# A change to a kernel

A Trainium2 kernel in raw Bass. Each change is traced through the code before it is run; then its result is given, and at the end why.

## The inputs

The reference program's inputs, by name, type and shape:

~~~text
x: float32 [50000, 160]
src: int32 [25000]
dst: int32 [25000]
edge_attr_10: float32 [25000, 10]
edge_attr_16: float32 [25000, 16]
edge_attr_4: float32 [25000, 4]
edge_attr_8: float32 [25000, 8]
node_vec1: float32 [50000, 1]
node_vec1_n2: float32 [50000, 1]
node_vec1_n3: float32 [50000, 1]
L0_gnn_W_sc_s: float32 [64, 64]
L0_gnn_W_sc_v: float32 [32, 32]
L0_gnn_W1_s: float32 [64, 64]
L0_gnn_W1_v: float32 [32, 32]
L0_gnn_W2_s: float32 [96, 64]
L0_gnn_W2_v: float32 [96, 32]
L0_gnn_W3: float32 [96, 1]
L0_gnn_fcW1: float32 [8, 64]
L0_gnn_fcW2: float32 [64, 192]
L1_gnn_W_si0: float32 [64, 64]
L1_gnn_W_si1: float32 [32, 32]
L1_gnn_W_l1_0: float32 [64, 64]
L1_gnn_W_l1_1: float32 [32, 32]
L1_gnn_W_l2_00: float32 [64, 64]
L1_gnn_W_l2_10: float32 [32, 64]
L1_gnn_W_l2_01: float32 [64, 32]
L1_gnn_W_l2_11: float32 [32, 32]
L1_gnn_W_fc1: float32 [10, 100]
L1_gnn_W_fc2: float32 [100, 192]
L2_gnn_Wfc1: float32 [16, 64]
L2_gnn_Wfc2: float32 [64, 192]
L2_gnn_Wsc0: float32 [64, 64]
L2_gnn_Wsc1: float32 [32, 32]
L2_gnn_Wl1_0: float32 [64, 64]
L2_gnn_Wl1_1: float32 [32, 32]
L2_gnn_Wl2_s: float32 [96, 64]
L2_gnn_Wl2_v: float32 [96, 32]
L2_gnn_Wa: float32 [96, 1]
L3_gnn_Ws_sc_a: float32 [64, 64]
L3_gnn_Wv_sc_a: float32 [32, 32]
L3_gnn_Ws_sc_c: float32 [64, 64]
L3_gnn_Wv_sc_c: float32 [32, 32]
L3_gnn_Ws_l1_a: float32 [64, 64]
L3_gnn_Wv_l1_a: float32 [32, 32]
L3_gnn_Ws_l1_c: float32 [64, 64]
L3_gnn_Wv_l1_c: float32 [32, 32]
L3_gnn_W_fc1: float32 [10, 100]
L3_gnn_W_fc2: float32 [100, 192]
L3_gnn_Ws_l2_a: float32 [96, 96]
L3_gnn_Wv_l2_a: float32 [96, 96]
L3_gnn_Ws_l2_c: float32 [96, 96]
L3_gnn_Wv_l2_c: float32 [96, 96]
L3_gnn_Ws_l3: float32 [96, 64]
L3_gnn_Wv_l3: float32 [96, 32]
~~~

## The kernel

This version passes the check below. Parts that the changes do not touch are left out, as marked.

~~~python
import numpy as np
import concourse.bass as bass
from concourse import mybir
from contextlib import ExitStack
N_NODES, N_EDGES = 50000, 25000
S, V = 64, 32
F = S + 3 * V
XW = F + 4
CH = 128
P = 128
BT = 4
NBLK = 100
NP = NBLK * BT * P
NPAIR = 98
NT = 2 * NPAIR
EP = NT * P
EA = 38
RING = 8
TRING = 4
SQRT_LAG = [2, 2, 2, 3]
APPLY_LAG = [4, 3, 3, 4]
STORE_LAG = [5, 4, 4, 5]
A_LEAD = [5, 2, 2, 2]
QUAD = 4
NRING = 8
X_EARLY = 4
OUT_LAG = 7
# ... lines 28 to 34 stand in the diff
W2C = T1 + 4 * V
W2C3 = 2 * (S + V + 4 * V)
# ... lines 37 to 40 left out
FAR = 262144.0
# ... lines 42 to 44 left out
SORT_COLS = 784
# ... lines 46 to 63 left out
    dict(fc1='L0_gnn_fcW1', fc2='L0_gnn_fcW2', s=['L0_gnn_W1_s'], v=['L0_gnn_W1_v'], cs=['L0_gnn_W_sc_s'],
         cv=['L0_gnn_W_sc_v'], l2s=['L0_gnn_W2_s'], l2v=['L0_gnn_W2_v'], ex='L0_gnn_W3'),
    dict(fc1='L1_gnn_W_fc1', fc2='L1_gnn_W_fc2', s=['L1_gnn_W_l1_0'], v=['L1_gnn_W_l1_1'], cs=['L1_gnn_W_si0'],
         cv=['L1_gnn_W_si1'], l2s=['L1_gnn_W_l2_00', 'L1_gnn_W_l2_10'], l2v=['L1_gnn_W_l2_01', 'L1_gnn_W_l2_11'],
         ex=None),
    dict(fc1='L2_gnn_Wfc1', fc2='L2_gnn_Wfc2', s=['L2_gnn_Wl1_0'], v=['L2_gnn_Wl1_1'], cs=['L2_gnn_Wsc0'],
         cv=['L2_gnn_Wsc1'], l2s=['L2_gnn_Wl2_s'], l2v=['L2_gnn_Wl2_v'], ex='L2_gnn_Wa'),
    dict(fc1='L3_gnn_W_fc1', fc2='L3_gnn_W_fc2', s=['L3_gnn_Ws_l1_a', 'L3_gnn_Ws_l1_c'],
         v=['L3_gnn_Wv_l1_a', 'L3_gnn_Wv_l1_c'], cs=['L3_gnn_Ws_sc_a', 'L3_gnn_Ws_sc_c'],
         cv=['L3_gnn_Wv_sc_a', 'L3_gnn_Wv_sc_c'], l2s=None, l2v=None, ex=None),
]
PACKED = [L["hid"] == 64 for L in LAYERS]
FC1C = [P if PACKED[l] else 2 * P for l in range(4)]
FC2C = [384 if PACKED[l] else 192 for l in range(4)]
WAT, WCOLS = [], 0
for l, L in enumerate(LAYERS):
    at = {}
    for key, width in (('fc1', FC1C[l]), ('fc2', FC2C[l]), ('w1', W1C * L["groups"])):
        at[key] = WCOLS
# ... lines 83 to 88 left out
def laid_out(w):
# ... lines 90 to 92 left out
    for l, L in enumerate(LAYERS):
        n, at, G = NAMES[l], WAT[l], L["groups"]
# ... lines 95 to 101 left out
        for key, tiles, of_s, of_v, width in (('w1', 2, 's', 'v', W1C), ('sc', BT, 'cs', 'cv', SCC)):
            for g in range(G):
                o = at[key] + width * g
                for t in range(tiles):
                    for piece in range(F // V):
                        row = t * F + V * piece
                        col = o + t * F + (S if row >= 4 * CH else 0)
                        if piece < 2:
                            block, of = slice(0, S), w[n[of_s][g]][V * piece:V * piece + V]
                        else:
                            block, of = slice(V * piece, V * piece + V), w[n[of_v][g]]
# ... lines 113 to 128 left out
def back(k, turn, lag, ring=RING):
    return (k - lag) % ring, turn + (k - lag) // ring
def steps(eng, first, last, steady, body, ring=RING):
# ... lines 132 to 139 left out
def within(q, lo, hi):
    return lo <= q < hi if isinstance(q, int) else True
def wait(eng, sem, value):
    if isinstance(value, int) and value <= 0:
        return
    eng.wait_ge(sem, value)
# ... lines 146 to 152 stand in the diff
        def sb(name, shape, dt=f32):
            return ctx.enter_context(nc.sbuf_tensor(name, shape, dt))
        def sem(name):
            return ctx.enter_context(nc.semaphore(name))
        def sems(name, n):
            return [sem(f"{name}{i}") for i in range(n)]
        xtab = [nodes] + [nc.dram_tensor(f"x_after_{l}", (NP, F), f32, kind="Internal").ap() for l in range(3)]
        agg = nc.dram_tensor("aggregates", (NP, AW), f32, kind="Internal").ap()
# ... lines 161 to 171 stand in the diff
        dst_marks = sb("dst_marks", [P, NPAIR, 2, 4])
        dst_count = sb("dst_count", [P, NPAIR, 2])
        ident = sb("ident", [P, P])
        ones = sb("ones", [P, 1])
        eps = sb("eps", [P, 1])
        half_pi = sb("half_pi", [P, 1])
        weights = sb("weights", [P, WCOLS])
# ... lines 179 to 181 left out
        fc1, fc2, w1 = ([weights[:, WAT[l][key]:WAT[l][key] + n(l)] for l in range(4)] for key, n in (
# ... lines 183 to 185 left out
        meta = sb("meta", [P, RING, MW])
        xg = sb("xg", [P, XGR, XC])
        nT = sb("nT", [P, 2, 5 * P])
        xT = nT[:, :, 0:3 * P]
# ... lines 190 to 202 stand in the diff
        an = arena[:, 0:n1].rearrange("p (r t c) -> p r t c", r=NRING, t=BT)
# ... lines 204 to 210 stand in the diff
        std = sb("std", [P, NRING, BT])
        newton = sb("newton", [P, 2, BT])
        rstd = sb("rstd", [P, NRING, BT])
# ... lines 214 to 218 left out
        def part(a, n, rows=NPAIR):
            return arena[0:rows, a:a + n]
# ... lines 221 to 231 left out
        dst1 = part(3028, 256)
        src1 = part(3284, 256)
        prv1 = part(3540, 256)
# ... lines 235 to 258 stand in the diff
        passed = {e: passed_any for e in ("sp", "gp", "pe", "dve", "act")}
        filled = sem("filled")
# ... lines 261 to 269 left out
        rows_in, attr_in0, weights_in, gates_in = sem("rows_in"), sem("attr_in0"), sem("weights_in"), sem("gates_in")
        ident_ready = sem("ident_ready")
# ... lines 272 to 282 stand in the diff
        marks_in, index_ready, count_chain, dst_ready = sems("marks_in", XGR), sem("index_ready"), sem("count_chain"), sem("dst_ready")
        extra_gated, tot_summed = sem("extra_gated"), sem("tot_summed")
        meta_in, ea_in = sems("meta_in", RING), sems("ea_in", XGR)
        gathered, spread = sems("gathered", RING), sems("spread", RING)
        turned, turned_out = sem("turned"), sem("turned_out")
# ... lines 288 to 296 stand in the diff
        nturned, nturned_out, sc_ready = sem("nturned"), sem("nturned_out"), sem("sc_ready")
        abs_ready, first_added, attr_copied = sem("abs_ready"), sem("first_added"), sem("attr_copied")
# ... lines 299 to 311 left out
        def edge_count(l, q):
            return q + (l * NPAIR + 1)
# ... lines 314 to 330 left out
        def _(sp):
# ... lines 332 to 336 left out
            sp.dma_start(pairs1, pair_rows(rec_pairs)).then_inc(rows_in, 16)
# ... lines 338 to 351 stand in the diff
                    if within(q, 0, NPAIR):
                        pair = q if isinstance(q, int) else sp.snap(q)
                        ea = rec_attr.rearrange("(q t p) c -> p q t c", t=2, p=P)
                        if l or within(q, RING, NPAIR):
                            wait(sp, spread[k], slot_count(l, k, turn - 1) * 32)
# ... lines 357 to 359 left out
                        wait(sp, turned, edge_count(l, q - XGR))
                        alone(sp, passed["sp"])
                        sp.dma_start(xg[:, k % XGR, EA_AT:XC].rearrange("p (t c) -> p t c", t=2)[:, :, 0:L["rad"]],
# ... lines 363 to 369 stand in the diff
                else:
                    sp.wait_ge(sc_ready, 2 * NBLK * l)
                sp.dma_start(sc[l], self_rows[:, WAT[l]['sc']:WAT[l]['sc'] + SCC * L["groups"]]).then_inc(sc_in, 16)
# ... lines 373 to 380 left out
                def row_load(b, k):
                    at = b if isinstance(b, int) else sp.snap(b)
                    sp.dma_start(xn[:, place(k)], xrows[bass.ds(at, 1)].rearrange("o p c -> (o p) c")).then_inc(x_in[k], 16)
# ... lines 384 to 388 left out
                for k in range(X_EARLY):
# ... lines 390 to 398 stand in the diff
                        wait(sp, x_added, b + ({0: 1, 3: NBLK + 1}[l] - NRING) if not isinstance(b, int) or b >= NRING else 0)
                    elif not isinstance(b, int) or b >= NRING:
                        wait(sp, sc_ready, 2 * (b + (l * NBLK + 1 - NRING)))
                    alone(sp, passed["sp"])
                    sp.dma_start(an[:, k].rearrange("p t c -> p (t c)"),
                                 arows[bass.ds(at, 1)].rearrange("o p c -> (o p) c")).then_inc(a_in[k], 16)
                def node_loads(b, k, turn):
# ... lines 406 to 408 left out
                    if l == 3 and within(b, OUT_LAG, NBLK + OUT_LAG):
                        kk, tt = back(k, turn, OUT_LAG, NRING)
# ... lines 411 to 415 left out
                        sp.dma_start(out_rows[bass.ds(done, 1)].rearrange("o p c -> (o p) c"), xn[:, place(kk)]).then_inc(stored[kk], 16)
# ... lines 417 to 428 left out
        def _(gp):
            gp.memset(ident[:, :], 0.0).then_inc(ident_ready, 1)
# ... lines 431 to 439 left out
            with gp.If(unsorted > 0):
                gp.iota(sort_a.bitcast(i32), pattern=[[1, SORT_COLS]], base=0, channel_multiplier=0).then_inc(iota_ready, 1)
                gp.iota(sort_s[:, 0:1].bitcast(i32), pattern=[[0, 1]], base=0, channel_multiplier=1).then_inc(iota_ready, 1)
# ... lines 443 to 449 stand in the diff
                    gp.dma_start(sort_pair, pairs[bass.ds(t * P, P), :]).then_inc(sort_io, 16)
                    gp.dma_start(sort_attr, eattr[bass.ds(t * P, P), :]).then_inc(sort_io, 16)
# ... lines 452 to 460 left out
            gp.engine_nop().then_inc(records_ready, 1)
            gp.wait_ge(meta_ready, 1)
            for l in range(4):
                def edge_moves(q, k, turn):
                    if within(q, 0, NPAIR):
                        gp.wait_ge(meta_in[k], slot_count(l, k, turn) * 16)
                        wait(gp, turned, edge_count(l, q - XGR))
                        if l == 0:
                            wait(gp, y_ready, edge_count(l, q - XGR))
# ... lines 470 to 476 left out
                    if within(q, 6, NPAIR + 6):
                        kk, tt = back(k, turn, 6)
# ... lines 479 to 562 left out
                def gate_and_add(b, k, turn):
# ... lines 564 to 579 left out
                    row = an[:, k, :, 2:AW]
# ... lines 581 to 588 left out
                def add_both(b, k, turn):
                    kk, tt = back(k, turn, 1, NRING)
# ... lines 591 to 596 left out
                    if within(b, 1, NBLK + 1):
# ... lines 598 to 604 left out
                        gp.tensor_tensor(x[:, 2:4], x[:, 2:4], second[:, kk % XGR, 2:4], ALU.add).then_inc(second_added, 1)
# ... lines 606 to 616 left out
        def _(pe):
            pe.wait_ge(ident_ready, 2)
            pe.wait_ge(viol_ready, 1)
            nc.tensor.matmul(bank[0][0:1, 0:1], viol, ones[0:NPAIR, 0:1], start=True, stop=True).then_inc(viol_summed, 1)
            for t in range(2):
                last = nc.tensor.transpose(bank[1][:, t * NPAIR:(t + 1) * NPAIR], dst0[:, t * P:(t + 1) * P],
                                           ident[0:NPAIR, 0:NPAIR])
            last.then_inc(cols_turned, 1)
            pe.wait_ge(fields_ready, 1)
# ... lines 626 to 639 stand in the diff
                last = nc.tensor.transpose(bank[6][0:96, 96 * j:96 * j + 96], raw[0:96, o + 96 * j:o + 96 * j + 96],
                                           ident[0:96, 0:96])
            last.then_inc(l2_done, 1)
            pe.wait_ge(l2_copied, 1)
            for g in range(2):
# ... lines 645 to 647 left out
                for c, row, first, end in V_BLOCKS:
                    v = strip + P + MF + first - row
# ... lines 650 to 655 stand in the diff
                L = LAYERS[l]
# ... lines 657 to 659 left out
                def edge_products(q, k, turn):
                    k2 = k % 2
                    given, made = within(q, 0, NPAIR), within(q, 1, NPAIR + 1)
                    sent, mapped = within(q, 3, NPAIR + 3), within(q, 4, NPAIR + 4)
                    if given:
                        pe.wait_ge(gathered[k], slot_count(l, k, turn) * 32)
                        pe.wait_ge(ea_in[k % XGR], given_count(l, k, turn) * 16)
                        wait(pe, turned_out, edge_count(l, q - 1))
                        for c in range(3):
# ... lines 669 to 692 stand in the diff
                            rows_of = lambda a, e: w2[l][:, a:e]
                            first = T1
                        else:
                            if t == 0:
                                wait(pe, tot_out[1], edge_count(l, q - 5))
                            else:
                                pe.wait_ge(tot_out[0], edge_count(l, q - 4))
                            part_of = lambda a, e: by_group(tb[t][:, 0:AW3])[:, :, a:e]
# ... lines 701 to 709 stand in the diff
                    if made:
                        k1 = (k - 1) % 2
                        pe.wait_ge(h_act, edge_count(l, q - 1))
                        wait(pe, wy_ready, edge_count(l, q - 2))
# ... lines 714 to 721 left out
                        if G == 1:
                            wait(pe, f_free, edge_count(l, q - 2))
# ... lines 724 to 727 left out
                        else:
                            wait(pe, f_summed, q - 1)
# ... lines 730 to 748 left out
                def node_products(b, k, turn):
                    kk, tt = back(k, turn, 1, NRING)
                    has_new, has_old = within(b, 0, NBLK), within(b, 1, NBLK + 1)
                    if has_new:
                        to = two_banks[k % 2]
# ... lines 754 to 812 left out
        def _(act):
# ... lines 814 to 820 left out
            for run in range(Z_FIRST):
                wait(act, zeroed[run % Z_OPEN], 16 * (run // Z_OPEN))
                clear(run)
            act.wait_ge(meta_ready, 1)
            act.wait_ge(weights_ready, 1)
            for l in range(4):
# ... lines 827 to 829 left out
                def edge_copies(q, k, turn):
                    k2 = k % 2
# ... lines 832 to 835 left out
                    if within(q, 0, NPAIR):
# ... lines 837 to 848 stand in the diff
                        if t == 0 and (l or within(q, 8, NPAIR + 8)):
                            wait(act, spread[k], slot_count(l, k, turn - 1) * 32)
                        if l < 2:
                            last = nc.scalar.activation(tot[:, kk % TRING, t, 0:AW], tb[t][:, 0:AW], ACT.Copy)
                        elif l == 2:
                            nc.scalar.activation(of_extra[:, t:t + 1], tb[t][:, 0:1], ACT.Copy,
                                                 scale=meta[:, kk, 18 + 3 * t:19 + 3 * t]).then_inc(extra_gated, 1)
# ... lines 856 to 883 left out
                def sines(b, k):
                    four = slice(k, k + QUAD)
# ... lines 886 to 893 left out
                def node_copies(b, k, turn):
                    if l < 3 and within(b, STORE_LAG[l], NBLK + STORE_LAG[l]):
                        kk, tt = back(k, turn, STORE_LAG[l], NRING)
# ... lines 897 to 910 left out
                    if l == 3 and within(b, 1, NBLK + 1):
                        kk, tt = back(k, turn, 1, NRING)
# ... lines 913 to 922 left out
                    if l and within(b, SQRT_LAG[l], NBLK + SQRT_LAG[l]):
                        kk, tt = back(k, turn, SQRT_LAG[l], NRING)
                        act.wait_ge(mv_ready, node_count(l, b - SQRT_LAG[l]))
                        nc.scalar.activation(std[:, kk, :], mv[:, kk, :, 1], ACT.Sqrt, bias=eps[:, :]).then_inc(std_ready, 1)
                    if within(b, APPLY_LAG[l], NBLK + APPLY_LAG[l]):
                        kk, tt = back(k, turn, APPLY_LAG[l], NRING)
                        act.wait_ge(shift_ready, node_count(l, b - APPLY_LAG[l]))
                        for t in range(BT):
                            row = xn[:, place(kk), t * F:(t + 1) * F]
# ... lines 932 to 936 left out
        def _(dve):
            count = [0]
            def link(ins):
                count[0] += 1
                ins.then_inc(chain, 1)
                dve.wait_ge(chain, count[0])
            link(nc.vector.memset(prev0, -1))
            dve.engine_nop().then_inc(filled, 1)
            nc.vector.memset(blank, 0.0).then_inc(blank_ready, 1)
# ... lines 946 to 953 stand in the diff
            nc.vector.tensor_copy(prv0[:, 0:1], prev0[:, 1:2])
            link(nc.vector.tensor_copy(prv0[:, 1:256], pairs0.rearrange("q (e c) -> q e c", c=2)[:, 0:255, 1]))
            link(nc.vector.tensor_tensor(less0, dst0, prv0, ALU.is_lt))
            nc.vector.tensor_reduce(viol, less0, AX.X, ALU.max).then_inc(viol_ready, 1)
# ... lines 958 to 964 left out
            with dve.If(unsorted > 0):
                dve.wait_ge(iota_ready, 2)
                edge, rank, lesser, equal, start = (sort_s[:, c:c + 1] for c in (1, 2, 3, 4, 5))
                nc.vector.tensor_copy(sort_iota, sort_a.bitcast(i32)).then_inc(sort_chain, 1)
                nc.vector.tensor_copy(edge, sort_s[:, 0:1].bitcast(i32)).then_inc(sort_chain, 1)
# ... lines 970 to 974 left out
                with dve.Fori(0, NT) as t:
                    n = [0]
                    def then(ins, at):
                        ins.then_inc(sort_chain, 1)
                        dve.wait_ge(sort_chain, at)
                        alone(dve, passed["dve"])
                    b0 = t * per + 2
                    then(nc.vector.tensor_copy(sort_s[:, 6:7], dall[:, bass.ds(t, 1)]), b0 + 1)
                    then(nc.vector.memset(rank, 0.0), b0 + 2)
# ... lines 984 to 990 stand in the diff
                        then(nc.vector.scalar_tensor_tensor(out=sort_a, in0=sort_iota, scalar=start, in1=sort_b,
                                                            op0=ALU.is_lt, op1=ALU.mult), b1 + 4)
                        then(nc.vector.tensor_reduce(equal, sort_a, AX.X, ALU.add), b1 + 5)
# ... lines 994 to 997 left out
                    nc.vector.tensor_copy(sort_s[:, 8:9].bitcast(i32), rank).then_inc(pos_ready, 1)
# ... lines 999 to 1003 left out
            dve.engine_nop().then_inc(rows_blank, 1)
            dve.wait_ge(rows_in, 48)
            two = lambda ap: ap.rearrange("q (e c) -> q e c", c=2)
            nc.vector.tensor_copy(dst1, two(pairs1)[:, :, 1])
            nc.vector.tensor_copy(src1, two(pairs1)[:, :, 0])
# ... lines 1009 to 1042 stand in the diff
            in_place = lambda ap, c: scaled(ap, ap, c)
            for l, L in enumerate(LAYERS):
# ... lines 1045 to 1057 left out
            strips = l2_rows[0:MF, :].rearrange("p (g c) -> p g c", g=2)
            for j, at in ((0, 0), (1, P + MF)):
# ... lines 1060 to 1069 stand in the diff
                def scale_self():
                    dve.wait_ge(sc_in, 16 * (l + 1))
                    for g in range(G):
                        for t in range(BT):
# ... lines 1074 to 1076 left out
                            last = in_place(sc[l][:, s_end:s_end + 3 * V], L["scv"])
                    last.then_inc(sc_scaled, 1)
                def edge_vectors(q, k, turn):
# ... lines 1080 to 1122 stand in the diff
                    if G == 1:
                        dve.wait_ge(gathered[k], slot_count(l, k, turn) * 32)
                        wait(dve, msg_ready, edge_count(l, q - 1))
                        if l == 0:
                            pair = q if isinstance(q, int) else dve.snap(q)
                            nc.vector.tensor_copy(meta[:, k, 14:16], xg[:, k % XGR, 0:2])
                            nc.vector.tensor_copy(meta[:, k, 16:18], xg[:, k % XGR, 2 * XW - 4:2 * XW - 2]).then_inc(src_attr, 1)
# ... lines 1130 to 1136 left out
                    else:
                        y = sh
                        wait(dve, msg_ready, edge_count(l, q - 1))
# ... lines 1140 to 1159 left out
                    nc.vector.tensor_tensor(dprod[:, :, :, :], wy[:, k2, :, 1:4, S:96], fv, ALU.mult).then_inc(dprod_ready, 1)
# ... lines 1161 to 1164 left out
                    if G == 1:
                        last.then_inc(f_free, 1)
# ... lines 1167 to 1175 stand in the diff
                    base = b * 2 + 2 * l * NBLK
                    kk, tt = back(k, turn, 1, NRING)
                    ka = (k - 2) % NRING if k % 2 == 0 else 0
                    stt = nc.vector.scalar_tensor_tensor
# ... lines 1180 to 1184 left out
                    for n in range(3):
                        ops += [lambda: stt(out=a, in0=y, scalar=-0.5, in1=v, op0=ALU.mult, op1=ALU.mult),
                                lambda: nc.vector.tensor_tensor(c, a, y, ALU.mult),
                                lambda to=y if n < 2 else found: stt(out=to, in0=c, scalar=1.5, in1=y, op0=ALU.add, op1=ALU.mult)]
# ... lines 1189 to 1294 left out
                if l == 1:
                    dve.wait_ge(marks_kept, NPAIR)
                    done = [0]
                    def then(ins):
# ... lines 1299 to 1312 stand in the diff
                    then(nc.vector.reciprocal(dst_count[:, :, :], dst_count[:, :, :]))
                    then(nc.vector.tensor_tensor(dst_count[:, :, :], dst_count[:, :, :], dst_count[:, :, :], ALU.mult))
# ... lines 1315 to 1317 left out
                    dve.engine_nop().then_inc(dst_ready, 1)
def kernel(**inputs):
# ... lines 1320 to 1327 left out
    wide = np.concatenate([marks, np.zeros((N_NODES, 1), np.float32)], axis=1)
# ... lines 1329 to 1349 left out
~~~

## The check

Each version is built for the chip and then run in the instruction-level simulator with its race detector on. The run must end, and the outputs must be finite and agree with the reference within bounds. A version can fail by a data race, a semaphore race, a deadlock, NaN or inf, wrong values, a read of memory that it has not written, or a refusal by the build. The simulator fills memory that was never written with NaN and refuses most reads of bytes that still belong to an earlier tile.

## Change 1, to the kernel above

~~~diff
--- before.py
+++ after.py
@@ -28,7 +28,7 @@
 XGR = 4
 AW = 2 + F
 AW3 = 2 * F
-MW = 26
+MW = 24
 MF = 96
 MC = 4 * MF
 T1 = 2 + S + V
@@ -146,7 +146,7 @@
 def alone(eng, passed):
     eng.sem_inc(passed, 1)
 def build(nc, nodes, front, back_rows, gate_rows, pairs, first4, eattr, main, small, self_rows, mark_rows, out):
-    f32, i32 = mybir.dt.float32, mybir.dt.int32
+    f32, i32, bf16 = mybir.dt.float32, mybir.dt.int32, mybir.dt.bfloat16
     ALU, ACT, AX = mybir.AluOpType, mybir.ActivationFunctionType, mybir.AxisListType
     ctx = ExitStack()
     with ctx:
@@ -161,11 +161,11 @@
         rec_pairs = nc.dram_tensor("sorted_pairs", (EP, 2), i32, kind="Internal").ap()
         rec_attr = nc.dram_tensor("sorted_attr", (EP, EA), f32, kind="Internal").ap()
         rec_first4 = nc.dram_tensor("sorted_first4", (EP, 4), f32, kind="Internal").ap()
-        dst_row = nc.dram_tensor("sorted_dst", (1, EP), f32, kind="Internal").ap()
+        flag_row = nc.dram_tensor("run_flags", (1, EP), bf16, kind="Internal").ap()
         dst_row0 = nc.dram_tensor("given_dst", (1, EP), f32, kind="Internal").ap()
-        same_all = sb("same_all", [P, EP])
+        wide = sb("wide", [P, EP])
+        flags_all = wide[:, 0:EP // 2].bitcast(bf16)
         meta_all = sb("meta_all", [P, NPAIR, MW])
-        dst_col = sb("dst_col", [P, NPAIR, 2])
         dst_index = sb("dst_index", [P, NPAIR, 2], i32)
         index_ring = sb("index_ring", [P, XGR, 2], i32)
         mark_ring = sb("mark_ring", [P, XGR, 2, 4])
@@ -190,13 +190,12 @@
         yv = sb("yv", [P, 2, 2, 4])
         msg = sb("msg", [P, 2, 2, 4, MF])
         dprod = sb("dprod", [P, 2, 3, 32])
-        carry = sb("carry", [P, 4, 3])
         arena = sb("arena", [P, NRING * BT * (F + AW)])
-        o1, o2, o3, o4 = 512, 512 + 4 * 384, 512 + 4 * 384 + 4 * F, 512 + 4 * 384 + 4 * F + 4 * MC
+        o1, o2, o3, o4 = 512, 512 + 4 * 384, 512 + 4 * 384 + 4 * F, 512 + 4 * 384 + 4 * F + 2 * 3 * 2 * P
         hT = arena[:, 0:o1].rearrange("p (b c) -> p b c", b=2)
         wy = arena[:, o1:o2].rearrange("p (b t h c) -> p b t h c", b=2, t=2, h=4)
         fsum = arena[:, o2:o3].rearrange("p (b t c) -> p b t c", b=2, t=2)
-        aggT = arena[:, o3:o4].rearrange("p (b t h e) -> p b t h e", b=2, t=2, h=3)
+        aggT = arena[:, o3:o4].rearrange("p (b h e) -> p b h e", b=2, h=3)
         tot = arena[:, o4:o4 + TRING * 2 * (2 + AW3)].rearrange("p (r t c) -> p r t c", r=TRING, t=2)
         n1 = NRING * BT * AW
         n2 = n1 + NRING * BT * F
@@ -204,7 +203,7 @@
         xn = arena[:, n1:n2].rearrange("p (r c) -> p r c", r=NRING)
         place = lambda k: (k + NRING - X_EARLY) % NRING
         assert o4 + TRING * 2 * (2 + AW3) <= n1 + place(0) * BT * F
-        second = same_all[:, 0:XGR * BT * F].rearrange("p (r t c) -> p r t c", r=XGR, t=BT)
+        second = wide[:, EP // 2:EP // 2 + XGR * BT * F].rearrange("p (r t c) -> p r t c", r=XGR, t=BT)
         attr = sb("attr", [P, NRING, BT, 3])
         stats = sb("stats", [P, 2, BT, 6])
         mv = sb("mv", [P, NRING, BT, 2])
@@ -235,24 +234,23 @@
         nxt1 = part(3796, 1)
         same1 = part(3800, 256)
         idx1 = part(4056, 256)
-        goes_on = part(4312, 2)
-        comes_in = part(4314, 2)
-        one_run = part(4316, 2)
-        later1 = part(4320, 256)
+        flag1 = part(4312, P).bitcast(bf16)
+        later1 = part(7020, 256)
+        run1 = part(6200, 256)
+        count1 = part(6456, 256)
+        count_in = part(6712, 1)
         sort_iota = arena[:, 4580:4580 + SORT_COLS]
         sort_a = arena[:, 5364:5364 + SORT_COLS]
         sort_b = arena[:, 6148:6148 + SORT_COLS]
         sort_s = arena[:, 6932:6948]
         sort_pair = arena[:, 6948:6950].bitcast(i32)
         sort_attr = arena[:, 6952:6952 + EA]
-        attr_rows = same_all[0:NPAIR, 4096:4096 + 256 * 4]
+        attr_rows = wide[0:NPAIR, EP // 2:EP // 2 + 256 * 4]
         blank = arena[:, 7424:7424 + ZN]
         raw = nT[:, :, :].rearrange("p b c -> p (b c)")[:, 0:SMALL]
-        flags1 = part(6200, 4 * P).rearrange("q (f e) -> q f e", f=4)
+        count_last, count_whole, count_past = (part(6720 + NPAIR * n, NPAIR, 1) for n in range(3))
         L2_STRIP = P + 3 * MF
         l2_rows = arena[:, 5364:5364 + 2 * L2_STRIP]
-        count_last, count_run, count_in, count_on = (weights[0:1, n * NT:(n + 1) * NT] for n in range(4))
-        assert 4 * NT <= WAT[1]['fc1']
         two_banks = [ctx.enter_context(nc.psum_tensor(f"bank{i}", [P, 1024], f32)) for i in range(4)]
         bank = [two_banks[i // 2][:, (i % 2) * 512:(i % 2) * 512 + 512] for i in range(8)]
         passed_any = sem("passed")
@@ -272,11 +270,11 @@
         chain = sem("chain")
         fields_ready, cols_turned = sem("fields_ready"), sem("cols_turned")
         l2_done, l2_copied = sem("l2_done"), sem("l2_copied")
-        dst_out, dst_in, weights_ready, same_ready = sem("dst_out"), sem("dst_in"), sem("weights_ready"), sem("same_ready")
-        dst_in_first = sem("dst_in_first")
+        flags_out, flags_in, weights_ready = sem("flags_out"), sem("flags_in"), sem("weights_ready")
+        flags_in_first = sem("flags_in_first")
         meta_ready = sem("meta_ready")
-        CHAIN_DST = 7
-        counted, last_in = sem("counted"), sem("last_in")
+        CHAIN_FLAGS = 9
+        counts_ready, counts_turned = sem("counts_ready"), sem("counts_turned")
         blank_ready = sem("blank_ready")
         zeroed = sems("zeroed", Z_OPEN)
         marks_kept = sem("marks_kept")
@@ -288,9 +286,8 @@
         h_ready, h_act, f_ready, w_ready = sem("h_ready"), sem("h_act"), sem("f_ready"), sem("w_ready")
         y_ready, wy_ready, dprod_ready, msg_ready = sem("y_ready"), sem("wy_ready"), sem("dprod_ready"), sem("msg_ready")
         fa_out, f_summed, f_free = sem("fa_out"), sem("f_summed"), sem("f_free")
-        summed, summed_out = sems("summed", 2), sems("summed_out", 2)
+        msg_turned, scanned = sem("msg_turned"), sem("scanned")
         tot_ready, tot_out = sems("tot_ready", 2), sems("tot_out", 2)
-        carried, mended = sem("carried"), sems("mended", 2)
         half_done = sem("half_done")
         TRIG_OPS, ROOT_OPS = 7, 12
         x_in, a_in, stored = sems("x_in", NRING), sems("a_in", NRING), sems("stored", NRING)
@@ -338,14 +335,14 @@
             sp.dma_start(prev1[1:NPAIR, :], pair_rows(rec_pairs)[0:NPAIR - 1, 510:512]).then_inc(rows_in, 16)
             sp.dma_start(next1[0:NPAIR - 1, :], pair_rows(rec_pairs)[1:NPAIR, 0:2]).then_inc(rows_in, 16)
             sp.dma_start(attr_rows, pair_rows(rec_first4)).then_inc(attr_in0, 16)
-            sp.wait_ge(chain, CHAIN_DST)
-            sp.dma_start(dst_row.rearrange("o (q e) -> (o q) e", q=NPAIR), dst1).then_inc(dst_out, 16)
-            sp.wait_ge(dst_out, 16)
+            sp.wait_ge(chain, CHAIN_FLAGS)
+            sp.dma_start(flag_row.rearrange("o (q e) -> (o q) e", q=NPAIR), flag1).then_inc(flags_out, 16)
+            sp.wait_ge(flags_out, 16)
             piece = EP // 7
-            def bring_dst(c, landed):
-                sp.dma_start(same_all[:, c * piece:(c + 1) * piece], dst_row[:, c * piece:(c + 1) * piece].to_broadcast([P, piece]))\
+            def bring_flags(c, landed):
+                sp.dma_start(flags_all[:, c * piece:(c + 1) * piece], flag_row[:, c * piece:(c + 1) * piece].to_broadcast([P, piece]))\
                     .then_inc(landed, 16)
-            bring_dst(0, dst_in_first)
+            bring_flags(0, flags_in_first)
             for l in range(4):
                 L = LAYERS[l]
                 def edge_loads(q, k, turn):
@@ -363,7 +360,7 @@
                                      ea[:, bass.ds(pair, 1), :, L["at"]:L["at"] + L["rad"]]
                                      .rearrange("p o t c -> p (o t) c")).then_inc(ea_in[k % XGR], 16)
                         if l == 0 and isinstance(q, int) and RING - 1 <= q < RING + 5:
-                            bring_dst(1 + (q - (RING - 1)), dst_in)
+                            bring_flags(1 + (q - (RING - 1)), flags_in)
                 if l == 0:
                     sp.wait_ge(meta_ready, 1)
                     sp.wait_ge(attr_moved, 16)
@@ -390,9 +387,6 @@
                     row_load(k, k)
                 for k in range(RING):
                     sp.wait_ge(spread[k], 32 * slot_uses[k] * (l + 1))
-                if l == 1:
-                    sp.wait_ge(counted, NPAIR)
-                    sp.dma_start(count_last, dst_count[P - 1:P, :, :].rearrange("p q t -> p (q t)")).then_inc(last_in, 16)
                 def aggregate_load(b, k):
                     at = b if isinstance(b, int) else sp.snap(b)
                     if l in (0, 3):
@@ -443,7 +437,7 @@
                 gp.dma_start(dst_row0.rearrange("o (q e) -> (o q) e", q=NPAIR), dst0).then_inc(sort_dma, 16)
                 gp.wait_ge(sort_dma, 16)
                 gp.wait_ge(attr_moved, 16)
-                gp.dma_start(same_all[:, :].rearrange("p (a n) -> p a n", n=EP // 4),
+                gp.dma_start(wide[:, :].rearrange("p (a n) -> p a n", n=EP // 4),
                              dst_row0.rearrange("o (a n) -> o a n", n=EP // 4).to_broadcast([P, 4, EP // 4])).then_inc(bcast_in, 16)
                 gp.sem_inc(ranks_free, 1)
                 with gp.Fori(0, NT) as t:
@@ -626,14 +620,14 @@
             pe.wait_ge(attr_in0, 16)
             rows = attr_rows.rearrange("q (t e c) -> q t e c", t=2, c=4)
             cols = [f[:, t * P:(t + 1) * P] for f in (src1, idx1, dst1) for t in range(2)]
-            cols += [flags1[:, t, :] for t in range(2)]
             cols += [rows[:, t, :, c] for t in range(2) for c in range(4)]
-            cols += [flags1[:, 2 + t, :] for t in range(2)]
             for n, c in enumerate(cols):
                 o = (n % 4) * NPAIR
-                to = bank[2 + n // 4] if n < 16 else bank[0]
-                last = nc.tensor.transpose(to[:, o:o + NPAIR], c, ident[0:NPAIR, 0:NPAIR])
+                last = nc.tensor.transpose(bank[2 + n // 4][:, o:o + NPAIR], c, ident[0:NPAIR, 0:NPAIR])
             last.then_inc(cols_turned, 1)
+            pe.wait_ge(counts_ready, 1)
+            nc.tensor.transpose(bank[0][0:1, 0:NPAIR], count1[:, 255:256], ident[0:NPAIR, 0:NPAIR])
+            nc.tensor.transpose(bank[0][0:1, P:P + NPAIR], run1[:, 255:256], ident[0:NPAIR, 0:NPAIR]).then_inc(counts_turned, 1)
             o = L2_AT
             pe.wait_ge(weights_in, 32)
             for j in range(4):
@@ -650,6 +644,12 @@
                     last = nc.tensor.matmul(bank[7][:, at + S + V * c:at + S + V * (c + 1)], l2_rows[0:MF, v:v + P],
                                             raw[0:MF, o + 448:o + 480], start=True, stop=True)
             last.then_inc(l2_done, 1)
+            pe.wait_ge(counts_ready, 2)
+            nc.tensor.matmul(bank[0][0:NPAIR, 2 * P:2 * P + 1], count_past, ones[0:1, 0:1], start=True, stop=True).then_inc(counts_turned, 1)
+            pe.wait_ge(counts_ready, 3)
+            for t in range(2):
+                last = nc.tensor.transpose(bank[1][:, t * NPAIR:(t + 1) * NPAIR], count1[:, t * P:(t + 1) * P], ident[0:NPAIR, 0:NPAIR])
+            last.then_inc(counts_turned, 1)
             pe.wait_ge(weights_ready, 1)
             pe.wait_ge(meta_ready, 1)
             for l in range(4):
@@ -669,24 +669,16 @@
                             last = nc.tensor.transpose(bank[0][:, c * P:(c + 1) * P], xg[:, k % XGR, 4 + c * CH:4 + (c + 1) * CH], ident[:, :])
                         last.then_inc(turned, 1)
                     if sent:
-                        here = [((q - 3) * 2 + t) * P for t in range(2)]
-                        if not isinstance(q, int):
-                            here = [pe.snap(at) for at in here]
                         pe.wait_ge(msg_ready, edge_count(l, q - 3))
-                        if l == 0:
-                            pe.wait_ge(same_ready, (q - 2) * 2)
+                        wait(pe, scanned, edge_count(l, q - 4))
                         for t in range(2):
-                            wait(pe, summed_out[t], edge_count(l, q - 4))
-                            wait(pe, mended[t], edge_count(l, q - 4))
-                            alone(pe, passed["pe"])
                             words = msg[:, (k - 3) % 2, t].rearrange("p h f -> p (h f)")
                             for c in range(3):
-                                last = nc.tensor.matmul(bank[5 + t][:, c * P:(c + 1) * P], words[:, c * P:(c + 1) * P],
-                                                        same_all[:, bass.ds(here[t], P)], start=True, stop=True)
-                            last.then_inc(summed[t], 1)
+                                at = (c % 2) * 2 * P + t * P
+                                last = nc.tensor.transpose(bank[5 + c // 2][:, at:at + P], words[:, c * P:(c + 1) * P], ident[:, :])
+                        last.then_inc(msg_turned, 1)
                     def second_map(t):
-                        pe.wait_ge(summed_out[t], edge_count(l, q - 4))
-                        pe.wait_ge(mended[t], edge_count(l, q - 4))
+                        pe.wait_ge(scanned, edge_count(l, q - 4))
                         if G == 1:
                             wait(pe, tot_out[t], edge_count(l, q - 5))
                             part_of = lambda a, e: tb[t][:, a:e]
@@ -701,9 +693,9 @@
                             rows_of = lambda a, e: w2[l].rearrange("p (g c) -> p g c", g=2)[:, :, a:e]
                             first = S + V
                         mm = nc.tensor.matmul
-                        mm(part_of(0, first), aggT[:, k2, t, 0, :], rows_of(0, first), start=True, stop=False)
-                        mm(part_of(first, first + 2 * V), aggT[:, k2, t, 2, :], rows_of(first + 2 * V, first + 4 * V), start=False, stop=False)
-                        mm(part_of(first - V, first + V), aggT[:, k2, t, 1, :], rows_of(first, first + 2 * V), start=False, stop=True)\
+                        mm(part_of(0, first), aggT[:, k2, 0, t * P:(t + 1) * P], rows_of(0, first), start=True, stop=False)
+                        mm(part_of(first, first + 2 * V), aggT[:, k2, 2, t * P:(t + 1) * P], rows_of(first + 2 * V, first + 4 * V), start=False, stop=False)
+                        mm(part_of(first - V, first + V), aggT[:, k2, 1, t * P:(t + 1) * P], rows_of(first, first + 2 * V), start=False, stop=True)\
                             .then_inc(tot_ready[t], 1)
                     if mapped:
                         second_map(0)
@@ -837,12 +829,6 @@
                         act.wait_ge(turned, edge_count(l, q))
                         wait(act, f_ready, edge_count(l, q - 2))
                         nc.scalar.activation(xT[:, k2, :], bank[0][:, 0:3 * P], ACT.Copy).then_inc(turned_out, 1)
-                    if within(q, 3, NPAIR + 3):
-                        for t in range(2):
-                            act.wait_ge(summed[t], edge_count(l, q - 3))
-                            wait(act, tot_ready[t], edge_count(l, q - 5))
-                            sums = bank[5 + t][:, 0:MC].rearrange("p (h e) -> p h e", h=3)
-                            nc.scalar.activation(aggT[:, (k - 3) % 2, t, :, 1:P], sums[:, :, 1:P], ACT.Copy).then_inc(summed_out[t], 1)
                     def totals(t):
                         kk, tt = back(k, turn, 4)
                         act.wait_ge(tot_ready[t], edge_count(l, q - 4))
@@ -946,8 +932,8 @@
             nc.vector.memset(ones[:, :], 1.0)
             nc.vector.memset(half_pi[:, :], float(np.pi / 2))
             nc.vector.memset(eps[:, :], EPS)
-            nc.vector.memset(carry[:, :, :], 0.0)
             nc.vector.memset(xg[:, :, :], 0.0)
+            nc.vector.memset(meta_all[:, :, 4:6], 0.0)
             link(nc.vector.memset(meta_all[:, :, 14:MW], 0.0))
             dve.wait_ge(given_in, 32)
             nc.vector.tensor_copy(dst0, pairs0.rearrange("q (e c) -> q e c", c=2)[:, :, 1])
@@ -984,7 +970,7 @@
                     then(nc.vector.tensor_copy(start, edge), b0 + 3)
                     with dve.Fori(0, CH) as c:
                         b1 = t * per + c * 7 + 5
-                        cols = same_all[:, bass.ds(c * SORT_COLS, SORT_COLS)]
+                        cols = wide[:, bass.ds(c * SORT_COLS, SORT_COLS)]
                         then(nc.vector.tensor_scalar(sort_a, cols, sort_s[:, 6:7], None, ALU.is_lt), b1 + 1)
                         then(nc.vector.tensor_reduce(lesser, sort_a, AX.X, ALU.add), b1 + 2)
                         then(nc.vector.tensor_scalar(sort_b, cols, sort_s[:, 6:7], None, ALU.is_equal), b1 + 3)
@@ -1009,34 +995,27 @@
             nc.vector.tensor_copy(nxt1, next1[:, 1:2])
             nc.vector.tensor_copy(prv1[:, 0:1], prev1[:, 1:2])
             link(nc.vector.tensor_copy(prv1[:, 1:256], two(pairs1)[:, 0:255, 1]))
-            assert count[0] == CHAIN_DST
             link(nc.vector.tensor_tensor(same1, dst1, prv1, ALU.is_equal))
-            by_tile = lambda ap: ap.rearrange("q (t e) -> q t e", t=2)
-            nc.vector.tensor_tensor(goes_on[:, 0:1], dst1[:, P - 1:P], dst1[:, P:P + 1], ALU.is_equal)
-            nc.vector.tensor_tensor(goes_on[:, 1:2], dst1[:, 2 * P - 1:2 * P], nxt1, ALU.is_equal)
-            nc.vector.tensor_copy(comes_in, by_tile(same1)[:, :, 0])
-            link(nc.vector.tensor_tensor(one_run, by_tile(dst1)[:, :, 0], by_tile(dst1)[:, :, P - 1], ALU.is_equal))
-            nc.vector.memset(by_tile(same1)[:, :, 0], 0.0)
-            wide = lambda ap: ap[:, :, None].to_broadcast([NPAIR, 2, P])
-            nc.vector.tensor_copy(flags1[:, 0:2, :], wide(comes_in))
-            nc.vector.tensor_tensor(flags1[:, 2:4, :], wide(comes_in), wide(one_run), ALU.mult)
-            for t in range(2):
-                last = nc.vector.tensor_scalar(later1[:, t * P:(t + 1) * P], dst1[:, t * P:(t + 1) * P],
-                                               dst1[:, (t + 1) * P - 1:(t + 1) * P], goes_on[:, t:t + 1], ALU.is_equal, ALU.mult)
-            link(last)
-            link(nc.vector.tensor_tensor(same1, same1, later1, ALU.max))
-            link(nc.vector.scalar_tensor_tensor(out=idx1, in0=same1, scalar=FAR, in1=dst1, op0=ALU.mult, op1=ALU.add))
+            nc.vector.tensor_copy(flag1, same1)
+            nc.vector.tensor_copy(later1[:, 0:255], same1[:, 1:256])
+            link(nc.vector.tensor_tensor(later1[:, 255:256], dst1[:, 255:256], nxt1, ALU.is_equal))
+            assert count[0] == CHAIN_FLAGS
+            link(nc.vector.scalar_tensor_tensor(out=idx1, in0=later1, scalar=FAR, in1=dst1, op0=ALU.mult, op1=ALU.add))
             dve.engine_nop().then_inc(fields_ready, 1)
+            nc.vector.memset(count_past, 0.0)
+            link(nc.vector.memset(later1, 1.0))
+            link(nc.vector.tensor_tensor_scan(count1, same1, later1, 0.0, ALU.mult, ALU.add))
+            link(nc.vector.memset(later1, 0.0))
+            link(nc.vector.tensor_tensor_scan(run1, same1, later1, 1.0, ALU.mult, ALU.add))
+            dve.engine_nop().then_inc(counts_ready, 1)
             dve.wait_ge(cols_turned, 2)
             four = lambda b: b[:, 0:4 * NPAIR].rearrange("p (f q) -> p f q", f=4)
             by_field = lambda ap: ap.rearrange("p q f -> p f q")
             nc.vector.tensor_copy(by_field(meta_all[:, :, 0:4].bitcast(i32)), four(bank[2]))
-            nc.vector.tensor_copy(by_field(dst_col[:, :, :]), four(bank[3])[:, 0:2])
             nc.vector.tensor_copy(by_field(dst_index[:, :, :]), four(bank[3])[:, 0:2])
-            nc.vector.tensor_copy(by_field(meta_all[:, :, 4:6]), four(bank[3])[:, 2:4])
-            nc.vector.tensor_copy(by_field(meta_all[:, :, 24:26]), four(bank[0])[:, 0:2])
-            nc.vector.tensor_copy(by_field(meta_all[:, :, 6:10]), four(bank[4]))
-            link(nc.vector.tensor_copy(by_field(meta_all[:, :, 10:14]), four(bank[5])))
+            nc.vector.tensor_copy(by_field(meta_all[:, :, 6:8]), four(bank[3])[:, 2:4])
+            nc.vector.tensor_copy(by_field(meta_all[:, :, 8:12]), four(bank[4]))
+            link(nc.vector.tensor_copy(by_field(meta_all[:, :, 12:14]), four(bank[5])[:, 0:2]))
             dve.engine_nop().then_inc(meta_ready, 1)
             dve.wait_ge(weights_in, 32)
             scaled = lambda to, of, c: nc.vector.tensor_scalar(to, of, float(c), None, ALU.mult)
@@ -1060,10 +1039,22 @@
                 last = nc.vector.tensor_copy(strips[:, :, at:at + MF],
                                              bank[6][0:MF, 2 * j * MF:2 * (j + 1) * MF].rearrange("p (g c) -> p g c", g=2))
             last.then_inc(l2_copied, 1)
+            dve.wait_ge(counts_turned, 1)
+            nc.vector.tensor_copy(count_last, bank[0][0:1, 0:NPAIR])
+            link(nc.vector.tensor_copy(count_whole, bank[0][0:1, P:P + NPAIR]))
+            link(nc.vector.tensor_tensor_scan(count_past[:, 1:NPAIR], count_whole[:, 0:NPAIR - 1], count_last[:, 0:NPAIR - 1],
+                                              0.0, ALU.mult, ALU.add))
+            dve.engine_nop().then_inc(counts_ready, 1)
+            dve.wait_ge(counts_turned, 2)
+            link(nc.vector.tensor_copy(count_in, bank[0][0:NPAIR, 2 * P:2 * P + 1]))
+            link(nc.vector.scalar_tensor_tensor(out=count1, in0=run1, scalar=count_in, in1=count1, op0=ALU.mult, op1=ALU.add))
+            dve.engine_nop().then_inc(counts_ready, 1)
             dve.wait_ge(l2_done, 2)
             link(scaled(w2[3][:, :], bank[7][:, 0:W2C3], LAYERS[3]["conv"]))
+            dve.wait_ge(counts_turned, 3)
+            link(nc.vector.tensor_copy(dst_count[:, :, :].rearrange("p q t -> p t q"),
+                                       bank[1][:, 0:2 * NPAIR].rearrange("p (t q) -> p t q", t=2)))
             dve.engine_nop().then_inc(weights_ready, 1)
-            dflat = dst_col[:, :, :].rearrange("p q t -> p (q t)")
             for l in range(4):
                 L = LAYERS[l]
                 G = L["groups"]
@@ -1080,43 +1071,35 @@
                     k2 = k % 2
                     if isinstance(q, int) and q == 4:
                         scale_self()
-                    if l == 0 and within(q, 0, NPAIR):
-                        dve.wait_ge(dst_in_first, 16)
-                        if not isinstance(q, int) or q >= 14:
-                            dve.wait_ge(dst_in, 96)
-                        for t in range(2):
-                            tile = q * 2 + t
-                            cols = same_all[:, tile * P:(tile + 1) * P] if isinstance(q, int) else same_all[:, bass.ds(tile * P, P)]
-                            of = dflat[:, tile:tile + 1] if isinstance(q, int) else dflat[:, bass.ds(tile, 1)]
-                            nc.vector.tensor_scalar(cols, cols, of, None, ALU.is_equal).then_inc(same_ready, 1)
                     if l == 3 and within(q, 4, NPAIR + 4):
                         kk, tt = back(k, turn, 4)
                         dve.wait_ge(tot_out[1], edge_count(l, q - 4))
                         alone(dve, passed["dve"])
                         nc.vector.tensor_tensor(tot[:, kk % TRING, :, 2:AW], tot[:, kk % TRING, :, 2:AW],
                                                 tot[:, kk % TRING, :, AW:AW + F], ALU.add).then_inc(tot_summed, 1)
-                    if l == 1 and within(q, 0, NPAIR):
-                        pair = q if isinstance(q, int) else dve.snap(q)
-                        cols = same_all[:, q * (2 * P):(q + 1) * (2 * P)] if isinstance(q, int) else same_all[:, bass.ds(q * (2 * P), 2 * P)]
-                        nc.vector.tensor_reduce(dst_count[:, bass.ds(pair, 1), :].rearrange("p o t -> p (o t)"),
-                                                cols.rearrange("p (t e) -> p t e", t=2), AX.X, ALU.add).then_inc(counted, 1)
-                    def mend(t):
-                        kk, tt = back(k, turn, 2)
-                        dve.wait_ge(summed_out[t], edge_count(l, q - 2))
-                        wait(dve, tot_ready[t], edge_count(l, q - 4))
-                        wait(dve, carried, 2 * (q + l * NPAIR) - (4 - t))
+                    def running_sums():
+                        slot = k2
+                        dve.wait_ge(msg_turned, edge_count(l, q - 2))
+                        if l == 0:
+                            dve.wait_ge(flags_in_first, 16)
+                            if not isinstance(q, int) or q >= 16:
+                                dve.wait_ge(flags_in, 96)
+                        for t in range(2):
+                            wait(dve, tot_ready[t], edge_count(l, q - 4))
+                        wait(dve, scanned, edge_count(l, q - 3))
                         alone(dve, passed["dve"])
-                        sums = bank[5 + t][:, 0:MC].rearrange("p (h e) -> p h e", h=3)
-                        stt = nc.vector.scalar_tensor_tensor
-                        at = 2 * (kk % 2) + t
-                        stt(out=carry[:, (at + 1) % 4, :], in0=carry[:, at, :], scalar=meta[:, kk, 24 + t:25 + t], in1=sums[:, :, P - 1],
-                            op0=ALU.mult, op1=ALU.add).then_inc(carried, 1)
-                        stt(out=aggT[:, kk % 2, t, :, 0], in0=carry[:, at, :], scalar=meta[:, kk, 4 + t:5 + t], in1=sums[:, :, 0],
-                            op0=ALU.mult, op1=ALU.add).then_inc(mended[t], 1)
+                        row = (q - 2) * (2 * P)
+                        if not isinstance(q, int):
+                            row = dve.snap(row)
+                        for c in range(3):
+                            turned_msg = bank[5 + c // 2][:, (c % 2) * 2 * P:(c % 2 + 1) * 2 * P]
+                            before = 0.0 if isinstance(q, int) and q == 2 else aggT[:, 1 - slot, c, 2 * P - 1:2 * P]
+                            last = nc.vector.tensor_tensor_scan(aggT[:, slot, c, :], flags_all[:, bass.ds(row, 2 * P)], turned_msg,
+                                                                before, ALU.mult, ALU.add)
+                        last.then_inc(scanned, 1)
+                    if within(q, 2, NPAIR + 2):
+                        running_sums()
                     if not within(q, 0, NPAIR):
-                        if within(q, 2, NPAIR + 2):
-                            mend(0)
-                            mend(1)
                         return
                     dve.wait_ge(meta_in[k], slot_count(l, k, turn) * 16)
                     sh = meta[:, k, 6:14].rearrange("p (t c) -> p t c", t=2)
@@ -1167,9 +1150,6 @@
                     dve.wait_ge(dprod_ready, edge_count(l, q))
                     nc.vector.tensor_reduce(msg[:, k2, :, 0, S:MF], dprod[:, :, :, :].rearrange("p t d v -> p t v d"),
                                             AX.X, ALU.add).then_inc(msg_ready, 1)
-                    if within(q, 2, NPAIR):
-                        mend(0)
-                        mend(1)
                 steps(dve, 0, NPAIR + (4 if l == 3 else 2), EDGE_STEADY if l else FIRST_STEADY, edge_vectors)
                 def node_vectors(b, k, turn):
                     k2 = k % 2
@@ -1299,14 +1279,6 @@
                         done[0] += 1
                         ins.then_inc(count_chain, 1)
                         dve.wait_ge(count_chain, done[0])
-                    dve.wait_ge(last_in, 16)
-                    by_pair = lambda row: row.rearrange("p (q t) -> p q t", t=2)
-                    nc.vector.tensor_copy(by_pair(count_in), meta_all[0:1, :, 4:6])
-                    then(nc.vector.tensor_copy(by_pair(count_on), meta_all[0:1, :, 24:26]))
-                    then(nc.vector.tensor_tensor_scan(count_run, count_on, count_last, 0.0, ALU.mult, ALU.add))
-                    then(nc.vector.tensor_tensor(count_run[:, 0:NT - 1], count_run[:, 0:NT - 1], count_in[:, 1:NT], ALU.mult))
-                    firsts = dst_count[0:1, :, :].rearrange("p q t -> p (q t)")[:, 1:NT]
-                    then(nc.vector.tensor_tensor(firsts, firsts, count_run[:, 0:NT - 1], ALU.add))
                     per_tile = meta_all[:, :, 18:24].rearrange("p q (t c) -> p q t c", t=2)
                     a_dst, c_dst, s_dst = (dst_marks[:, :, :, c] for c in range(3))
                     then(nc.vector.tensor_scalar(dst_count[:, :, :], dst_count[:, :, :], 1.0, None, ALU.max))
~~~

### Trace

1. Hunks in order.
- `MW` 26 to 24.
- `bf16` named.
- DRAM `flag_row` (1, EP) bf16; `wide` replaces `same_all`; `flags_all` is its first half as bf16; `dst_col` removed.
- `carry` removed; `aggT` becomes [2, 3, 256].
- `second` moves to `wide[:, EP//2:]`.
- New arena parts `flag1`, `run1`, `count1`, `count_in`; `later1` and `attr_rows` moved; `count_last`, `count_whole`, `count_past`.
- Semaphores `flags_*`, `counts_ready`, `counts_turned`, `msg_turned`, `scanned`; `CHAIN_FLAGS = 9`.
- SP stores `flag1`, broadcasts in 7 pieces; `last_in` load removed.
- GP and the sort loop rename to `wide`.
- PE: 14 transposes; count transposes into banks 0, 1; a one-row matmul; message transposes into banks 5, 6; `second_map` slices.
- ACT: copy of banks 5, 6 removed.
- DVE: memset of `meta_all[4:6]`; flags, scans, meta copies; count carry; `running_sums` replaces `mend`; old count fix-up removed.

2. Layout. EP = 25088, EP//2 = 12544 words hold 25088 bf16. `second` ends at 12544 + 2560, inside `wide`. o4 = 512 + 1536 + 640 + 1536 = 4224, unchanged since 4·MC = 1536. `flag1` 4312..4440; `run1` 6200..6456; `count1` ..6712; `count_in` 6712; count rows 6720..7014; `later1` 7020..7276, below `blank` at 7424. `l2_rows` is 5364..5364 + 832 = 6196, clear of `run1`. SBUF use shrinks.

3. Chain count. The old assert gave 7 after the `prv1` link; `same1` makes 8, `later1[:, 255:256]` makes 9. SP waits for 9. `tensor_copy(flag1, same1)` precedes that link on the Vector queue, which the Trainium skill, PSUM — Partial Sum Buffer, calls strict FIFO. The same form (unlinked write, then a link) covers `later1[:, 0:255]` before `idx1`, and `memset(count_past)` before the later scan. The constant agrees.

4. Setup scans. `count1` = same·state + 1 from 0 is the position in the run within a pair; `run1` is the running product of `same1` from 1. `count_past[j]` = whole[j-1]·past[j-1] + last[j-1], `count_past[0]` = 0. Adding `run1·count_in` gives the full position, which at the last edge of a run is the count. Only that edge keeps an index below `FAR`. All operands start at partition 0. Each memset of `later1` follows a link on its reader.

5. Setup handshake. PE sets `cols_turned` = 2, waits for `counts_ready` 1, which DVE gives before its `cols_turned` wait. DVE gives `l2_copied`, waits `counts_turned` 1, gives `counts_ready` 2; PE reaches that wait after `l2_done` = 2. Then `counts_turned` 2, `counts_ready` 3, `counts_turned` 3. Every value is met by one increment, and no cycle forms. Bank 0: DVE reads columns 0:98 and 128:226 under links before `counts_ready` 2, so the matmul into column 256 follows them. Bank 1 is rewritten after `counts_ready` 3. Earlier readers of banks 0 and 1 (lines 958 to 964) are left out; on DVE they precede `counts_ready` 1. `count1` is read by PE (column 255) before `counts_turned` 1 and rewritten after `counts_turned` 2. The matmul has K = 1, M = 98, N = 1, fp32, `start=True`.

6. Meta fields. `cols` order: src t0, t1, idx t0, t1 (bank 2), dst t0, t1, attr 0, 1 (bank 3), attr 2..5 (bank 4), attr 6, 7 (bank 5). The copies map attr 0..7 to fields 6..13 in order. Fields 4:6 are now zeroed, so a load of all 24 columns reads written bytes.

7. Banks 5 and 6 in the loop. PE step q turns pair q−3 after `scanned` ≥ edge_count(q−4), the completed scan of pair q−4. c = 0, 1 fill bank 5 columns 0:256, 256:512; c = 2 fills bank 6 columns 0:256; DVE reads the same spans after `msg_turned`. First use at q = 3 follows `weights_ready`. The scan takes one PSUM input only.

8. Slot of `aggT`. DVE step q scans pair q−2 into slot q%2 = pair%2. PE step q maps pair q−4 from slot k%2, same parity. The scan of pair p waits `tot_ready[t]` for pair p−2, PE's last read of that slot. `before` reads the other slot after `scanned` for pair p−1; at q = 2 it is 0.0, in every layer provided `steps` unrolls q = 2, which the left-out lines decide. ACT's reuse of `tot` and DVE's reuse of `msg` are ordered by waits that remain: `msg` slot for pair q was read by transposes of pair q−2, and DVE now waits `msg_turned` for q−2 first.

9. Could the move of `running_sums` to the head of the DVE step close a cycle? DVE step q needs `msg_turned` for pair q−2, produced in PE step q+1 in the `sent` block. Ahead of it in PE step q+1: `given` for pair q+1 waits `gathered`, `ea_in`, `turned_out` for q; `sent` waits `msg_ready` for q−2 and `scanned` for q−3, from DVE steps q−2 and q−1. `made` for pair q, which DVE step q needs afterwards, comes after `sent`. `tot_ready` for q−4 comes from PE step q: `second_map(0)` needs `scanned` q−4 and `tot_out` q−5; `made` there waits `wy_ready` q−2 (pair q−2 or earlier) and `f_free` q−2, from DVE step q−2. `turned_out` q comes from ACT step q, after ACT step q−1's totals, which need PE step q−1. The gather for q+1 waits `y_ready` for q−3. All of these come from earlier DVE steps. With q = 2: PE step 3 needs `msg_ready` for pair 0 only. Last: q = 99 scans pair 97, turned at PE step 100. No cycle on the printed lines.

10. Flags. A piece is 3584 = 14 pairs. Pair 13 is scanned at q = 15 from piece 0; pair 14 at q = 16 waits `flags_in` 96, all six pieces, issued at SP steps 7 to 12. The full count is the only value awaited. The broadcast writes the first half of `wide`, last read by the sort loop before `chain` 9; `attr_rows` now lies outside it.

11. Removed waits. `counted` and `last_in` guarded a count now finished before `weights_ready`. `attr_rows` shares bytes with `second`, read by PE in setup, written in the node phase. The setup arena parts overlap `tot` (4224 onward): `flag1` is read by SP's store, finished by `flags_out` before any edge load; `count1` lies in 4224..6800 and is read before `counts_turned` 3, hence before `weights_ready`.

12. Values. Edges are sorted by destination, so state = flag·state + message gives the run sum at the last edge, carried across pairs by `before`. Flags 0 and 1 are exact in bf16. Whether the builder accepts a bf16 input, a PSUM input, a register offset and a pointer seed together in a scan, the Trainium skill does not say beyond noting that VectorE converts operands to fp32; the output is fp32.

13. No fault follows from the printed lines. The riskiest access is the scan's read of banks 5 and 6 and of the other `aggT` slot, closed by `dve.wait_ge(msg_turned, ...)`, `wait(dve, scanned, edge_count(l, q - 3))` and PE's `wait(pe, scanned, edge_count(l, q - 4))`. The forecast is a pass.

Verdict before the run: it passes the check (chance of passing: 66 in 100).

### Result

The version passed the check. It also gave the right result on a Trainium2 chip.

## Why change 1 passed

A near version read memory that it had not written, or went out of bounds:

~~~text
RuntimeError: Attempt to read data for sbuf tensor meta_all (id: 7) accessed memory that's partially uninitialized
~~~

From that version to this one:

~~~diff
--- before.py
+++ after.py
@@ -934,4 +934,5 @@
             nc.vector.memset(eps[:, :], EPS)
             nc.vector.memset(xg[:, :, :], 0.0)
+            nc.vector.memset(meta_all[:, :, 4:6], 0.0)
             link(nc.vector.memset(meta_all[:, :, 14:MW], 0.0))
             dve.wait_ge(given_in, 32)
~~~

The change holds because every column of `meta_all` still has a writer before `meta_ready`. The kernel before the change filled columns 4:6 with `tensor_copy(by_field(meta_all[:, :, 4:6]), four(bank[3])[:, 2:4])`. The change drops that copy together with `mend`, which used those columns.

The remaining copies cover 0:4, 6:8, 8:12 and 12:14, and the linked memset covers `14:MW`, that is 14:24. This makes 22 of 24 columns. `nc.vector.memset(meta_all[:, :, 4:6], 0.0)` supplies the other two, ahead of that link and of `then_inc(meta_ready, 1)`.

The near version lacks only this memset, and its message calls `meta_all` "partially uninitialized", which fits a read that spans written columns and the gap. The message names no reader. It is likely the row load into `meta`, whose width is also `MW`, in lines that are left out.

The rule comes from the message and the check's description: a read such as that row load, if it covers unwritten bytes, is refused, whether or not they are used later. No printed line uses columns 4:6 any more, so the gap would likely be harmless on a chip (not run).

The other exposed place is the scan of banks 5 and 6. It is ordered by `dve.wait_ge(msg_turned, edge_count(l, q - 2))` and `wait(pe, scanned, edge_count(l, q - 4))`.

The trace in hindsight. Step 6 decided it by seeing columns 4:6 zeroed, though it assumed an unprinted load of all 24 columns. Step 13 ranked the scan as riskiest, while the near version broke at step 6's memset.

Step 5 rested on left-out readers of banks 0 and 1, step 8 on `steps` unrolling q = 2, and step 9 on partly unprinted waits. Step 3 rested on Vector queue order for the unlinked `flag1` copy.

The pass settles these doubts for the simulator. It also settles step 12's doubt: the build accepts a scan with bf16 flags, one PSUM input, a register offset and a pointer seed. The chip run gave the right result with it.

To carry over. When a change removes the copy that filled some columns of a packed record such as `meta_all`, list the column ranges of the remaining writers against the record's width. A gap fails the check as soon as a read such as that row load spans it, even if no instruction uses those columns.
